# A change to a kernel

A Trainium2 kernel in Tile for eight cores. Each change is traced through the code before it is run; then its result is given, and at the end why.

## The inputs

From the reference program:

~~~python
kernel_name = 'mk_adj_preln_d1_adj_256_38f256'
_drawn_inputs = setup_float32
def setup_float32(seed: int = 0):
    np.random.seed(seed)
    _w = jnp.asarray
    def _rec_inputs():
        import jax
        import jax.numpy as jnp
        _gk = jax.random.key(0)
        x = -0.0005207 + 1.001 * jax.random.normal(jax.random.fold_in(_gk, 1), (8192, 256), jnp.float32)
        _w = (1.0 + jnp.arange(8192, dtype=jnp.float32)) ** -0.5
        _w = _w / _w.mean()
        _pij = jnp.clip(0.000488281 * _w[:, None] * _w[None, :], 0.0, 1.0)
        _a = jax.random.uniform(jax.random.fold_in(_gk, 2), (8192, 8192)) < _pij
        _a = jnp.logical_or(_a, jnp.eye(8192, dtype=bool))
        _af = _a.astype(jnp.float32)
        adj = _af
        return x, adj
    x, adj = _rec_inputs()
    def _L0_gnn_setup():
        import jax, jax.numpy as jnp
        import numpy as np
        N = 8192
        F = 256
        NEG_INF = -9000000000000000.0
        ALPHA = 0.2
        THRESH = 1e-06
        key = jax.random.key(0)
        k1, k2, k3, k4 = jax.random.split(key, 4)
        x = jax.random.normal(k1, (N, F), jnp.float32)
        h0 = jax.random.normal(k2, (N, F), jnp.float32)
        limit = float(np.sqrt(6.0 / (2 * F + 1)) * 1.414)
        a = jax.random.uniform(k3, (2 * F, 1), jnp.float32, -limit, limit)
        temp = jnp.zeros((5,), jnp.float32)
        adj = jax.random.bernoulli(k4, 0.005, (N, N)).astype(jnp.float32)
        adj = jnp.maximum(adj, jnp.eye(N, dtype=jnp.float32))
        return {'x': x, 'h0': h0, 'a': a, 'temp': temp, 'adj': adj, 'l': 1}
    _L0_gnn_all = _L0_gnn_setup()
    _L0_gnn_in = {k: v for k, v in _L0_gnn_all.items() if k in ('h0', 'a', 'temp', )}
    del _L0_gnn_all
    return {
        "x": x,
        "adj": adj,
        "L0_gnn_h0": _L0_gnn_in["h0"],
        "L0_gnn_a": _L0_gnn_in["a"],
        "L0_gnn_temp": _L0_gnn_in["temp"],
    }
def setup_float32(seed=0):
    import zlib
    import numpy as np
    out = dict(_drawn_inputs(seed))
    spreads = {'L0_gnn_temp': (0.0, 0.8)}
    factors = {}
    for name, (base, spread) in spreads.items():
        noise = np.random.default_rng([zlib.crc32(name.encode()), seed]).standard_normal(out[name].shape)
        drawn = base * np.exp(spread * noise) if base else spread * noise
        out[name] = jnp.asarray(drawn.astype(out[name].dtype))
    for name, factor in factors.items():
        out[name] = (out[name] * factor).astype(out[name].dtype)
    return out
def setup_inputs():
    return {k: jnp.asarray(v).astype(jnp.bfloat16) for k, v in setup_float32(0).items()}
~~~

## The kernel

This version passes the check below.

~~~python
from contextlib import ExitStack
import numpy as np
import ml_dtypes
from concourse import mybir
BF = mybir.dt.bfloat16
F32 = mybir.dt.float32
A = mybir.AluOpType
AF = mybir.ActivationFunctionType
NA = 3
THRESH = 1e-6
EPS = 1e-5
POOL_G = (1, 3)
def input_shard_spec():
    c8 = ("core_a", "core_b", "hbm")
    return {"adj": (c8, None), "x": (c8, None), "L0_gnn_h0": (c8, None)}
def kernel(tc, ins, outs):
    nc = tc.nc
    adj, x, h0 = ins["adj"], ins["x"], ins["L0_gnn_h0"]
    a_in, temp = ins["L0_gnn_a"], ins["L0_gnn_temp"]
    out = outs[0]
    groups = [list(range(8))]
    p = np.arange(128)
    ident_d = nc.inline_tensor(np.eye(128).astype(ml_dtypes.bfloat16), name="c_ident")
    jm = np.zeros((128, 132), np.float32)
    jm[:, :128] = (p[:, None] % 32 == p[None, :] % 32)
    jm[:, 128:] = (p[:, None] // 32 == np.arange(4)[None, :])
    jm_d = nc.inline_tensor(jm, name="c_jm")
    adjv = adj.rearrange("(qi pb ii par) (R q c) -> par pb q ii qi R c", qi=4, pb=4, ii=32, par=2, R=8, q=4)
    def rows(t):
        return t.rearrange("(q pb jj par) f -> q jj pb (par f)", q=4, pb=4, jj=32, par=2)
    xv, h0v = rows(x), rows(h0)
    outv = out.rearrange("(R q pb jj par) f -> par pb q jj R f", R=8, q=4, pb=4, jj=32, par=2)
    xs = ExitStack()
    with tc.sbuf_pool(name="p0", bufs=1) as p0, tc.sbuf_pool(name="pw", bufs=1) as pw, tc.sbuf_pool(name="pm", bufs=1) as pm:
        hm = p0.tile([128, 8, 257], BF, name="hm")
        featA = p0.tile([128, 8, NA, 256], BF, name="featA")
        sm = p0.tile([128, 64], F32, name="sm")
        coe, Ds, invD = sm[:, 0:5], sm[:, 8:16], sm[:, 16:24]
        c2p, hc1, k0, nc3, gam = (sm[:, i:i + 1] for i in range(24, 29))
        c1c = sm[:, 1:2]
        kap, fs = sm[:, 32:40], sm[:, 40:48]
        DT = p0.tile([128, 8, 2], F32, name="DT")
        D2 = p0.tile([128, 8, 8], BF, name="D2")
        ucol = p0.tile([128, 8, 4], F32, name="ucol")
        c32 = p0.tile([128, 2], F32, name="c32")
        s2sb = p0.tile([128, 128], F32, name="s2sb")
        zz = p0.tile([128, 8, 5], F32, name="zz")
        Wt = [pw.tile([128, 32, 128, 2], BF, name=f"W{b}", offset=b * 16384) for b in range(8)]
        hoff = 7 * 16384
        O_ST, O_MX, O_H = 0, 12288, 20480 + 1024
        O_R = O_H + 32896
        O_SQ = O_R + 4096
        def ht(shape, dt, name, off):
            return pw.tile(shape, dt, name=name, offset=hoff + off)
        h_all = pm.tile([128, 8, 8, 257], BF, name="h_all", offset=O_H)
        r_row = pm.tile([128, 8, 256], BF, name="r_row", offset=O_R)
        rr = r_row[:].rearrange("p R c -> p (R c)")
        with tc.psum_pool(name="acc", bufs=2) as accp, tc.psum_pool(name="s2p", bufs=2) as s2p:
            with tc.collective(replica_groups=groups, shared_outs=[r_row[:], h_all[:], featA[:]], sems=4) as c1:
                xt = ht([128, 4, 2, 256], BF, "xt", 0)
                for q in range(4):
                    eng = nc.sync if q % 2 == 0 else nc.scalar
                    eng.dma_start(out=xt[32 * q:32 * q + 32].rearrange("p pb par f -> p pb (par f)"), in_=xv[q])
                ident = ht([128, 128], BF, "ident", 12288)
                nc.gpsimd.dma_start(ident[:], ident_d[:])
                jt = ht([128, 132], F32, "jt", 12288 + 256)
                nc.gpsimd.dma_start(jt[:], jm_d[:])
                a_sb = ht([128, 4], BF, "a_sb", 13120)
                nc.gpsimd.dma_start(a_sb[:], a_in.rearrange("(w p) o -> p (w o)", w=4, p=128))
                tb = ht([128, 5], BF, "tb", 13152)
                nc.gpsimd.dma_start(tb[:], temp[:].partition_broadcast(128))
                nc.vector.memset(c32[:, 0:1], 1.0 / 32)
                nc.vector.memset(c32[:, 1:2], EPS)
                h = ht([128, 8, 256], BF, "h", 4096)
                stats = ht([128, 8, 6], F32, "stats", 13184)
                mv = ht([128, 8, 2], F32, "mv", 13376)
                rstd = ht([128, 8], F32, "rstd", 13440)
                nmr = ht([128, 8], F32, "nmr", 13472)
                for k in range(8):
                    nc.vector.bn_stats(stats[:, k], xt[:, k % 4, k // 4])
                    nc.vector.bn_aggr(mv[:, k], stats[:, k])
                nc.scalar.activation(rstd[:], mv[:, :, 1], AF.Ln, bias=c32[:, 1:2])
                nc.scalar.activation(rstd[:], rstd[:], AF.Exp, scale=-0.5)
                nc.vector.scalar_tensor_tensor(nmr[:], mv[:, :, 0], -1.0, rstd[:], A.mult, A.mult)
                for k in range(8):
                    if k >= 4:
                        nc.scalar.activation(h[:, k], xt[:, k % 4, k // 4], AF.Relu, scale=rstd[:, k:k + 1], bias=nmr[:, k:k + 1])
                    else:
                        nc.vector.tensor_scalar(h[:, k], xt[:, k % 4, k // 4], mv[:, k, 0:1], rstd[:, k:k + 1], A.subtract, A.mult)
                nc.vector.tensor_scalar(h[:, 0:4], h[:, 0:4], 0.0, None, A.max)
                hT = ht([128, 2, 8, 128], BF, "hT", 8192)
                with tc.psum_pool(name="hps", bufs=1) as hps:
                    for fc in range(2):
                        tp = hps.tile([128, 8, 128], BF, name=f"tp{fc}")
                        for k in range(8):
                            nc.tensor.transpose(tp[:, k], h[:, k, fc * 128:(fc + 1) * 128], ident[:])
                        if fc == 0:
                            nc.vector.tensor_copy(hT[:, fc], tp[:])
                        else:
                            nc.scalar.copy(hT[:, fc], tp[:])
                    rps = hps.tile([128, 256], F32, name="rps")
                    fu = hps.tile([128, 48], F32, name="fu")
                    hTq = hT[:].rearrange("f c (par pb) (q jj) -> f c q pb jj par", par=2, q=4)
                    for q in range(4):
                        for fc in range(2):
                            nc.tensor.matmul(
                                rps[32 * q:32 * q + 32, :],
                                a_sb[:, 2 + fc:3 + fc].broadcast_to([128, 32]),
                                hTq[:, fc, q],
                                start=(fc == 0), stop=(fc == 1),
                            )
                    rmine = ht([128, 256], BF, "rmine", 13504)
                    nc.scalar.activation(rmine[:], rps[:], AF.Exp, scale=0.8)
                    c1.remote_dma_broadcast_einops(r_row[:], rmine[:], remote_sem=c1.sems[0], repeat="R p c -> S p R c")
                    c1.wait_inc(c1.sems[0], 16, acquire=[r_row[:]])
                    fps = fu[:, 0:16].rearrange("p (k w) -> p k w", w=2)
                    for k in range(8):
                        for fc in range(2):
                            nc.tensor.matmul(fps[:, k], hT[:, fc, k], a_sb[:, fc::2], start=(fc == 0), stop=(fc == 1))
                    fsb = ht([128, 8, 2], F32, "fsb", 14016)
                    nc.vector.tensor_copy(fsb[:], fps)
                    mk = ht([128, 8, 4], F32, "mk", 14080)
                    nc.vector.tensor_tensor(
                        mk[:], fsb[:, :, 0:1].broadcast_to([128, 8, 4]),
                        jt[:, 128:132].unsqueeze(1).broadcast_to([128, 8, 4]), A.mult,
                    )
                    ups = fu[:, 16:48]
                    nc.tensor.matmul(ups, jt[:, 0:128], mk[:].rearrange("p a b -> p (a b)"), start=True, stop=True)
                    nc.scalar.activation(ucol[:].rearrange("p a b -> p (a b)"), ups, AF.Exp, scale=-0.8)
                    D = Ds
                    nc.scalar.activation(D, fsb[:, :, 1], AF.Exp, scale=0.2)
                    nc.vector.tensor_copy(hm[:, :, 256], D)
                    for k in range(8):
                        nc.scalar.activation(hm[:, k, 0:256], h[:, k], AF.Copy, scale=D[:, k:k + 1])
                    for hh in range(2):
                        c1.remote_dma_broadcast_einops(
                            h_all[:, :, 4 * hh:4 * hh + 4], hm[:, 4 * hh:4 * hh + 4],
                            remote_sem=c1.sems[1 + hh], repeat="R p k f -> S p R k f",
                        )
                        c1.wait_inc(c1.sems[1 + hh], 16, acquire=[h_all[:, :, 4 * hh:4 * hh + 4]])
                    nc.scalar.activation(invD, fsb[:, :, 1], AF.Exp, scale=-0.2)
                    nc.scalar.activation(coe, tb[:], AF.Exp, scale=-1.0)
                    nc.vector.tensor_scalar(coe, coe, 1.0, None, A.add)
                    nc.vector.reciprocal(coe, coe)
                    c0c, c2c, c3c = sm[:, 0:1], sm[:, 2:3], sm[:, 3:4]
                    nc.vector.tensor_scalar(c2p, c2c, -1.0, 1.0, A.mult, A.add)
                    nc.vector.tensor_scalar(hc1, c1c, 0.5, None, A.mult)
                    nc.vector.tensor_scalar(nc3, c3c, -1.0, None, A.mult)
                    omc1 = sm[:, 29:30]
                    nc.vector.tensor_scalar(omc1, c1c, -1.0, 1.0, A.mult, A.add)
                    nc.vector.tensor_tensor(k0, omc1, c0c, A.mult)
                    nc.vector.tensor_tensor(gam, omc1, k0, A.subtract)
                    nc.vector.tensor_scalar(DT[:, :, 0], D, THRESH, None, A.mult)
                    nc.vector.tensor_scalar(DT[:, :, 1], D, -THRESH, None, A.mult)
                for hh in range(2):
                    nc.scalar.activation(D2[:, :, 4 * hh:4 * hh + 4], h_all[:, :, 4 * hh:4 * hh + 4, 256], AF.Square)
                ph2p = xs.enter_context(tc.psum_pool(name="ph2", bufs=1))
                for b in range(8):
                    par_i, pb_i = b // 4, b % 4
                    W = Wt[b]
                    Wf = W[:].rearrange("p k i t -> p k (i t)").bitcast(F32)
                    halves = ((0, 1024), (1024, 2048)) if b == 0 else ((0, 2048),)
                    sts = []
                    for g in range(4):
                        n = 4 * b + g
                        st = pm.tile([128, 2048], BF, name=f"st{n % 3}", offset=O_ST + 4096 * (n % 3))
                        for q in range(4):
                            nc.sync.dma_start(out=st[32 * q:32 * q + 32].rearrange("p (R c) -> p R c", R=8), in_=adjv[par_i, pb_i, q][:, g])
                        mx = pm.tile([128, 2048], BF, name=f"mx{n % 2}", offset=O_MX + 4096 * (n % 2))
                        eng = nc.gpsimd if g in POOL_G else nc.vector
                        for lo, hi in halves:
                            nc.vector.tensor_scalar(mx[:, lo:hi], rr[:, lo:hi], ucol[:, b, g:g + 1], None, A.max)
                            eng.tensor_tensor(st[:, lo:hi], st[:, lo:hi], mx[:, lo:hi], A.mult)
                            nc.vector.transpose(
                                Wf[:, lo // 64:hi // 64, 32 * g:32 * g + 32],
                                st[:, lo:hi].bitcast(F32).rearrange("p (k j) -> p k j", j=32),
                            )
                    acc = accp.tile([128, 257], F32, name="acc")
                    n = 0
                    for R in range(8):
                        for par in range(2):
                            for pb in range(4):
                                nc.tensor.matmul(
                                    acc[:], W[:, 4 * R + pb, :, par], h_all[:, R, 4 * par + pb, :],
                                    start=(n == 0), stop=(n == 63),
                                )
                                n += 1
                    s2 = s2p.tile([128, 132], F32, name="s2")
                    nr = 1 if b == 6 else 4
                    for r0 in range(0, 8, nr):
                        i = (r0 // nr) % 2
                        if b == 6:
                            sq = pm.tile([128, 4 * nr, 128, 2], BF, name=f"sqs{i}", offset=O_SQ + 2048 * i)
                        elif b == 7:
                            sq = pm.tile([128, 4 * nr, 128, 2], BF, name=f"sqe{i}", offset=8192 * i)
                        else:
                            sq = ht([128, 4 * nr, 128, 2], BF, f"sq{i}", 8192 * i)
                        nc.scalar.activation(sq[:], W[:, 4 * r0:4 * r0 + 4 * nr], AF.Square)
                        for R in range(r0, r0 + nr):
                            for par in range(2):
                                for pb in range(4):
                                    nc.tensor.matmul(
                                        s2[32 * pb:32 * pb + 32, 0:128],
                                        D2[:, R, 4 * par + pb:4 * par + pb + 1].broadcast_to([128, 32]),
                                        sq[:, 4 * (R - r0) + pb, :, par],
                                        start=(R == 0 and par == 0), stop=(R == 7 and par == 1),
                                    )
                    nc.scalar.copy(s2sb[:], s2[:, 0:128])
                    nc.tensor.matmul(s2[:, 128:129], s2sb[:], c32[:, 0:1], start=True, stop=True, skip_group_check=True)
                    zr, S2n, cD, tm, zD = (zz[:, b, i:i + 1] for i in range(5))
                    nc.vector.reciprocal(zr, acc[:, 256:257])
                    nc.vector.tensor_scalar(S2n, s2[:, 128:129], zr, zr, A.mult, A.mult)
                    nc.gpsimd.tensor_scalar(cD, S2n, -0.5, c2p, A.mult, A.add)
                    nc.gpsimd.tensor_tensor(zD, zr, Ds[:, b:b + 1], A.mult)
                    ft = acc[:, 0:256]
                    hb = hm[:, b, 0:256]
                    nc.scalar.activation(hb, hb, AF.Copy, scale=cD)
                    nc.vector.scalar_tensor_tensor(ft, acc[:, 0:256], zD, hb, A.mult, A.add)
                    nc.vector.tensor_scalar(hb, ft, DT[:, b, 0:1], DT[:, b, 1:2], A.min, A.max)
                    nc.vector.tensor_tensor(hb, ft, hb, A.subtract)
                    nc.gpsimd.tensor_scalar(tm, S2n, hc1, k0, A.mult, A.add)
                    nc.gpsimd.tensor_tensor(kap[:, b:b + 1], tm, invD[:, b:b + 1], A.mult)
                    nc.gpsimd.tensor_scalar(tm, tm, nc3, c1c, A.mult, A.add)
                    nc.gpsimd.tensor_tensor(fs[:, b:b + 1], tm, zr, A.mult)
                    if b == NA - 1:
                        c1.remote_dma_broadcast_einops(featA[:], hm[:, 0:NA, 0:256], remote_sem=c1.sems[3], repeat="R p k f -> S p R k f")
                        c1.wait_inc(c1.sems[3], 16, acquire=[featA[:]])
            NB = 8 - NA
            featB = pm.tile([128, 8, NB, 256], BF, name="featB", offset=0)
            with tc.collective(replica_groups=groups, shared_outs=[featB[:]], sems=1) as c2:
                c2.remote_dma_broadcast_einops(featB[:], hm[:, NA:8, 0:256], remote_sem=c2.sems[0], repeat="R p k f -> S p R k f")
                c2.wait_inc(c2.sems[0], 16, acquire=[featB[:]])
            og = [pm.tile([128, 8, 256], BF, name=f"og{b}", offset=O_H + 4096 * b) for b in range(8)]
            base = pm.tile([128, 4, 2, 256], BF, name="base", offset=O_R)
            h0t = pm.tile([128, 4, 2, 256], BF, name="h0t", offset=O_SQ)
            for q in range(4):
                nc.sync.dma_start(out=base[32 * q:32 * q + 32].rearrange("p pb par f -> p pb (par f)"), in_=xv[q])
                nc.sync.dma_start(out=h0t[32 * q:32 * q + 32].rearrange("p pb par f -> p pb (par f)"), in_=h0v[q])
            for b in range(8):
                tmp = pm.tile([128, 256], F32, name="tmp", offset=20480)
                nc.vector.scalar_tensor_tensor(tmp[:], hm[:, b, 0:256], kap[:, b:b + 1], base[:, b % 4, b // 4], A.mult, A.add)
                nc.vector.scalar_tensor_tensor(base[:, b % 4, b // 4], h0t[:, b % 4, b // 4], gam, tmp[:], A.mult, A.add)
            ph2 = [ph2p.tile([128, 2, 256], F32, name=f"ph{i}") for i in range(4)]
            with tc.collective(replica_groups=groups, shared_outs=[o[:] for o in og], sems=8) as c3:
                for b in range(8):
                    for R in range(8):
                        for k in range(NA):
                            nc.tensor.matmul(
                                ph2[b // 2][:, b % 2], Wt[b][:, 4 * R + k % 4, :, k // 4], featA[:, R, k],
                                start=(R == 0 and k == 0 and b % 2 == 0), stop=False, skip_group_check=True,
                            )
                for b in range(8):
                    for R in range(8):
                        for k in range(NB):
                            kk = NA + k
                            nc.tensor.matmul(
                                ph2[b // 2][:, b % 2], Wt[b][:, 4 * R + kk % 4, :, kk // 4], featB[:, R, k],
                                start=False, stop=(R == 7 and k == NB - 1), skip_group_check=True,
                            )
                    nc.vector.scalar_tensor_tensor(base[:, b % 4, b // 4], ph2[b // 2][:, b % 2], fs[:, b:b + 1], base[:, b % 4, b // 4], A.mult, A.add)
                    c3.remote_dma_broadcast_einops(og[b][:], base[:, b % 4, b // 4], remote_sem=c3.sems[b], repeat="R p f -> S p R f")
                    c3.wait_inc(c3.sems[b], 16, acquire=[og[b][:]])
                    for q in range(4):
                        eng = (nc.sync, nc.scalar)[q % 2]
                        eng.dma_start(out=outv[b // 4, b % 4, q], in_=og[b][32 * q:32 * q + 32])
            xs.close()
~~~

## The check

Each version is built for the chip and then run in the instruction-level simulator with its race detector on. The run must end, and the outputs must be finite and agree with the reference within bounds. A version can fail by a data race, a semaphore race, a deadlock, NaN or inf, wrong values, a read of memory that it has not written, or a refusal by the build. The simulator fills memory that was never written with NaN and refuses most reads of bytes that still belong to an earlier tile. Tile gives a tile its slot at its first write; tiles of one tag take their slots in the order in which the code first writes them, while other ready work may be reordered; a deadlock over slots is found when the kernel is built.

## Change 1, to the kernel above

~~~diff
--- before.py
+++ after.py
@@ -32,7 +32,7 @@
     outv = out.rearrange("(R q pb jj par) f -> par pb q jj R f", R=8, q=4, pb=4, jj=32, par=2)
     xs = ExitStack()
     with tc.sbuf_pool(name="p0", bufs=1) as p0, tc.sbuf_pool(name="pw", bufs=1) as pw, tc.sbuf_pool(name="pm", bufs=1) as pm:
-        hm = p0.tile([128, 8, 257], BF, name="hm")
+        hm = p0.tile([128, 8, 258], BF, name="hm")
         featA = p0.tile([128, 8, NA, 256], BF, name="featA")
         sm = p0.tile([128, 64], F32, name="sm")
         coe, Ds, invD = sm[:, 0:5], sm[:, 8:16], sm[:, 16:24]
@@ -46,17 +46,17 @@
         s2sb = p0.tile([128, 128], F32, name="s2sb")
         zz = p0.tile([128, 8, 5], F32, name="zz")
         Wt = [pw.tile([128, 32, 128, 2], BF, name=f"W{b}", offset=b * 16384) for b in range(8)]
-        hoff = 7 * 16384
+        hoff = 6 * 16384
         O_ST, O_MX, O_H = 0, 12288, 20480 + 1024
-        O_R = O_H + 32896
+        O_R = O_H + 33024
         O_SQ = O_R + 4096
         def ht(shape, dt, name, off):
             return pw.tile(shape, dt, name=name, offset=hoff + off)
-        h_all = pm.tile([128, 8, 8, 257], BF, name="h_all", offset=O_H)
+        h_all = pm.tile([128, 8, 8, 258], BF, name="h_all", offset=O_H)
         r_row = pm.tile([128, 8, 256], BF, name="r_row", offset=O_R)
         rr = r_row[:].rearrange("p R c -> p (R c)")
         with tc.psum_pool(name="acc", bufs=2) as accp, tc.psum_pool(name="s2p", bufs=2) as s2p:
-            with tc.collective(replica_groups=groups, shared_outs=[r_row[:], h_all[:], featA[:]], sems=4) as c1:
+            with tc.collective(replica_groups=groups, shared_outs=[r_row[:], h_all[:], featA[:]], sems=6) as c1:
                 xt = ht([128, 4, 2, 256], BF, "xt", 0)
                 for q in range(4):
                     eng = nc.sync if q % 2 == 0 else nc.scalar
@@ -76,28 +76,33 @@
                 mv = ht([128, 8, 2], F32, "mv", 13376)
                 rstd = ht([128, 8], F32, "rstd", 13440)
                 nmr = ht([128, 8], F32, "nmr", 13472)
-                for k in range(8):
-                    nc.vector.bn_stats(stats[:, k], xt[:, k % 4, k // 4])
-                    nc.vector.bn_aggr(mv[:, k], stats[:, k])
-                nc.scalar.activation(rstd[:], mv[:, :, 1], AF.Ln, bias=c32[:, 1:2])
-                nc.scalar.activation(rstd[:], rstd[:], AF.Exp, scale=-0.5)
-                nc.vector.scalar_tensor_tensor(nmr[:], mv[:, :, 0], -1.0, rstd[:], A.mult, A.mult)
-                for k in range(8):
-                    if k >= 4:
-                        nc.scalar.activation(h[:, k], xt[:, k % 4, k // 4], AF.Relu, scale=rstd[:, k:k + 1], bias=nmr[:, k:k + 1])
-                    else:
-                        nc.vector.tensor_scalar(h[:, k], xt[:, k % 4, k // 4], mv[:, k, 0:1], rstd[:, k:k + 1], A.subtract, A.mult)
-                nc.vector.tensor_scalar(h[:, 0:4], h[:, 0:4], 0.0, None, A.max)
+                for hh in range(2):
+                    ks = slice(4 * hh, 4 * hh + 4)
+                    for k in range(4 * hh, 4 * hh + 4):
+                        nc.vector.bn_stats(stats[:, k], xt[:, k % 4, k // 4])
+                        nc.vector.bn_aggr(mv[:, k], stats[:, k])
+                    nc.scalar.activation(rstd[:, ks], mv[:, ks, 1], AF.Ln, bias=c32[:, 1:2])
+                    nc.scalar.activation(rstd[:, ks], rstd[:, ks], AF.Exp, scale=-0.5)
+                    nc.vector.scalar_tensor_tensor(nmr[:, ks], mv[:, ks, 0], -1.0, rstd[:, ks], A.mult, A.mult)
+                    for k in range(4 * hh, 4 * hh + 4):
+                        if hh == 0 or k == 7:
+                            nc.scalar.activation(h[:, k], xt[:, k % 4, k // 4], AF.Relu, scale=rstd[:, k:k + 1], bias=nmr[:, k:k + 1])
+                        else:
+                            nc.vector.tensor_scalar(h[:, k], xt[:, k % 4, k // 4], mv[:, k, 0:1], rstd[:, k:k + 1], A.subtract, A.mult)
+                            nc.vector.tensor_scalar(h[:, k], h[:, k], 0.0, None, A.max)
                 hT = ht([128, 2, 8, 128], BF, "hT", 8192)
                 with tc.psum_pool(name="hps", bufs=1) as hps:
-                    for fc in range(2):
-                        tp = hps.tile([128, 8, 128], BF, name=f"tp{fc}")
-                        for k in range(8):
-                            nc.tensor.transpose(tp[:, k], h[:, k, fc * 128:(fc + 1) * 128], ident[:])
-                        if fc == 0:
-                            nc.vector.tensor_copy(hT[:, fc], tp[:])
-                        else:
-                            nc.scalar.copy(hT[:, fc], tp[:])
+                    tps = [hps.tile([128, 8, 128], BF, name=f"tp{fc}") for fc in range(2)]
+                    for hh in range(2):
+                        for fc in range(2):
+                            tp = tps[hh]
+                            for k in range(4):
+                                nc.tensor.transpose(tp[:, 4 * fc + k], h[:, 4 * hh + k, fc * 128:(fc + 1) * 128], ident[:])
+                            src = tp[:, 4 * fc:4 * fc + 4]
+                            if fc == 0:
+                                nc.vector.tensor_copy(hT[:, fc, 4 * hh:4 * hh + 4], src)
+                            else:
+                                nc.scalar.copy(hT[:, fc, 4 * hh:4 * hh + 4], src)
                     rps = hps.tile([128, 256], F32, name="rps")
                     fu = hps.tile([128, 48], F32, name="fu")
                     hTq = hT[:].rearrange("f c (par pb) (q jj) -> f c q pb jj par", par=2, q=4)
@@ -131,13 +136,13 @@
                     nc.scalar.activation(D, fsb[:, :, 1], AF.Exp, scale=0.2)
                     nc.vector.tensor_copy(hm[:, :, 256], D)
                     for k in range(8):
-                        nc.scalar.activation(hm[:, k, 0:256], h[:, k], AF.Copy, scale=D[:, k:k + 1])
-                    for hh in range(2):
+                        nc.vector.tensor_scalar(hm[:, k, 0:256], h[:, k], D[:, k:k + 1], None, A.mult)
+                    for hh in range(4):
                         c1.remote_dma_broadcast_einops(
-                            h_all[:, :, 4 * hh:4 * hh + 4], hm[:, 4 * hh:4 * hh + 4],
+                            h_all[:, :, 2 * hh:2 * hh + 2], hm[:, 2 * hh:2 * hh + 2],
                             remote_sem=c1.sems[1 + hh], repeat="R p k f -> S p R k f",
                         )
-                        c1.wait_inc(c1.sems[1 + hh], 16, acquire=[h_all[:, :, 4 * hh:4 * hh + 4]])
+                        c1.wait_inc(c1.sems[1 + hh], 16, acquire=[h_all[:, :, 2 * hh:2 * hh + 2]])
                     nc.scalar.activation(invD, fsb[:, :, 1], AF.Exp, scale=-0.2)
                     nc.scalar.activation(coe, tb[:], AF.Exp, scale=-1.0)
                     nc.vector.tensor_scalar(coe, coe, 1.0, None, A.add)
@@ -152,8 +157,7 @@
                     nc.vector.tensor_tensor(gam, omc1, k0, A.subtract)
                     nc.vector.tensor_scalar(DT[:, :, 0], D, THRESH, None, A.mult)
                     nc.vector.tensor_scalar(DT[:, :, 1], D, -THRESH, None, A.mult)
-                for hh in range(2):
-                    nc.scalar.activation(D2[:, :, 4 * hh:4 * hh + 4], h_all[:, :, 4 * hh:4 * hh + 4, 256], AF.Square)
+                nc.scalar.activation(D2[:], h_all[:, :, :, 256], AF.Square)
                 ph2p = xs.enter_context(tc.psum_pool(name="ph2", bufs=1))
                 for b in range(8):
                     par_i, pb_i = b // 4, b % 4
@@ -163,10 +167,14 @@
                     sts = []
                     for g in range(4):
                         n = 4 * b + g
-                        st = pm.tile([128, 2048], BF, name=f"st{n % 3}", offset=O_ST + 4096 * (n % 3))
+                        if b < 6 and n % 7 < 4:
+                            st = pw.tile([128, 2048], BF, name=f"sw{n % 7}", offset=7 * 16384 + 4096 * (n % 7))
+                        else:
+                            i = n % 7 - 4 if b < 6 else n % 3
+                            st = pm.tile([128, 2048], BF, name=f"st{i}", offset=O_ST + 4096 * i)
                         for q in range(4):
                             nc.sync.dma_start(out=st[32 * q:32 * q + 32].rearrange("p (R c) -> p R c", R=8), in_=adjv[par_i, pb_i, q][:, g])
-                        mx = pm.tile([128, 2048], BF, name=f"mx{n % 2}", offset=O_MX + 4096 * (n % 2))
+                        mx = pm.tile([128, 2048], BF, name=f"mx{g in POOL_G}", offset=O_MX + 4096 * (g in POOL_G))
                         eng = nc.gpsimd if g in POOL_G else nc.vector
                         for lo, hi in halves:
                             nc.vector.tensor_scalar(mx[:, lo:hi], rr[:, lo:hi], ucol[:, b, g:g + 1], None, A.max)
@@ -177,11 +185,11 @@
                             )
                     acc = accp.tile([128, 257], F32, name="acc")
                     n = 0
-                    for R in range(8):
-                        for par in range(2):
+                    for par in range(2):
+                        for R in range(8):
                             for pb in range(4):
                                 nc.tensor.matmul(
-                                    acc[:], W[:, 4 * R + pb, :, par], h_all[:, R, 4 * par + pb, :],
+                                    acc[:], W[:, 4 * R + pb, :, par], h_all[:, R, 4 * par + pb, 0:257],
                                     start=(n == 0), stop=(n == 63),
                                 )
                                 n += 1
@@ -193,6 +201,8 @@
                             sq = pm.tile([128, 4 * nr, 128, 2], BF, name=f"sqs{i}", offset=O_SQ + 2048 * i)
                         elif b == 7:
                             sq = pm.tile([128, 4 * nr, 128, 2], BF, name=f"sqe{i}", offset=8192 * i)
+                        elif b == 5:
+                            sq = pw.tile([128, 4 * nr, 128, 2], BF, name=f"sq5{i}", offset=7 * 16384 + 8192 * i)
                         else:
                             sq = ht([128, 4 * nr, 128, 2], BF, f"sq{i}", 8192 * i)
                         nc.scalar.activation(sq[:], W[:, 4 * r0:4 * r0 + 4 * nr], AF.Square)
@@ -223,8 +233,8 @@
                     nc.gpsimd.tensor_scalar(tm, tm, nc3, c1c, A.mult, A.add)
                     nc.gpsimd.tensor_tensor(fs[:, b:b + 1], tm, zr, A.mult)
                     if b == NA - 1:
-                        c1.remote_dma_broadcast_einops(featA[:], hm[:, 0:NA, 0:256], remote_sem=c1.sems[3], repeat="R p k f -> S p R k f")
-                        c1.wait_inc(c1.sems[3], 16, acquire=[featA[:]])
+                        c1.remote_dma_broadcast_einops(featA[:], hm[:, 0:NA, 0:256], remote_sem=c1.sems[5], repeat="R p k f -> S p R k f")
+                        c1.wait_inc(c1.sems[5], 16, acquire=[featA[:]])
             NB = 8 - NA
             featB = pm.tile([128, 8, NB, 256], BF, name="featB", offset=0)
             with tc.collective(replica_groups=groups, shared_outs=[featB[:]], sems=1) as c2:
~~~

### Trace

1. Hunks in order.
- `hm` widens from 257 to 258 columns per block.
- `hoff` moves the scratch from W7's range to W6's. `O_R` grows by 128, `h_all` becomes `[128, 8, 8, 258]`, and `sems=4` becomes `sems=6`.
- The layer norm is split into halves `hh`. ReLU work moves between ScalarE and VectorE.
- Transposes now fill `tps[hh]`, both `fc` in one bank, with copies of four blocks.
- `hm` scaling moves to VectorE. The broadcast becomes four pieces of two blocks on `sems[1..4]`.
- `D2` becomes one Square.
- `st` uses `sw0..3` in W7's range for `b < 6`. `mx` is indexed by `g in POOL_G`.
- The `acc` loop order becomes par, R, pb, with `h_all[..., 0:257]`.
- For `b == 5`, `sq5{i}` lies in W7's range.
- `featA` uses `sems[5]`.

2. Space is near the limit, so bytes are added.
- p0: hm 8·258·2 = 4128, featA 12288, sm 256, DT 64, D2 128, ucol 128, c32 8 (32 padded), s2sb 512, zz 160. This gives 17696.
- pw: 8·16384 = 131072.
- pm: O_H 21504 + 33024 = 54528 = O_R, + 4096 = 58624 = O_SQ, + 4096 = 62720.
- Total 211488, against about 208 KiB usable by the Trainium skill's SBUF page. It fits by about 1,300 bytes.
- `og` ends at O_H + 32768, below O_R, and `O_H + 33024` equals `O_R` exactly.

3. Who writes each column of the wider `hm`? Before the broadcast the writers are `nc.vector.tensor_copy(hm[:, :, 256], D)`, which fills column 256, and `nc.vector.tensor_scalar(hm[:, k, 0:256], ...)` for k = 0..7, which fills columns 0 to 255. Column 257 has no writer at this point. Later writers use `hb = hm[:, b, 0:256]`, so they never reach it either. No memset touches `hm`, and `hm` is a fresh tile in p0 with bufs=1.

4. Is column 257 read? The broadcast source is `hm[:, 2 * hh:2 * hh + 2]`, with no slice on the last axis, so it covers columns 0 to 257.
- hh = 0 reads blocks 0 and 1, which includes `hm[:, 0, 257]` and `hm[:, 1, 257]`.
- hh = 1 reads `hm[:, 2..3, 257]`.
- hh = 3 reads `hm[:, 6..7, 257]`.

Each piece therefore takes two never-written bf16 values per partition, which the simulator holds as NaN. In the old code 257 columns were exactly the written ones. This is a read of unwritten bytes on every schedule and on every core.

5. Does the value go further? It lands in `h_all[:, R, k, 257]`. The matmul takes `0:257`, `D2` takes index 256, and the featA and featB sends take `0:256`. The NaN therefore stops in `h_all` and reaches no output. A fault, if reported, is reported at the send itself, as a read of memory never written, not at the output.

6. Semaphores. The indices are 0 for r_row, `1 + hh` = 1, 2, 3, 4 for h_all, and 5 for featA, six in all. Each has one broadcast and one `wait_inc(..., 16, ...)`. The acquired slices 0:2, 2:4, 4:6 and 6:8 cover all eight blocks, and none is shared. `D2` reads all eight blocks and so depends on all four acquires.

7. Halved norm. For hh = 0, k = 0..3 go to ScalarE Relu using `nmr`. For hh = 1, k = 4, 5, 6 go to VectorE as subtract, mult, then max in place, and k = 7 goes to ScalarE. Every `h[:, k]` is written once in final form, and `rstd[:, ks]` and `nmr[:, ks]` are written before use in each half. `D[:, k:k + 1]` is a legal fp32 per-partition scalar for `hm`.

8. Transposes. `tps[0]` slots 0..3 hold fc = 0 of k 0..3, and slots 4..7 hold fc = 1. The copies go to `hT[:, fc, 4*hh:4*hh+4]`, so all sixteen blocks land in the layout `hTq` expects. Each tile is 2048 bytes, one bank. With rps and fu, hps takes four banks, and acc plus s2p take four, for eight in all. PE writing slots 4..7 while VectorE reads 0..3 is the same bank, but Tile's bank tracker orders it. The transposes never accumulate, so cleared bits do no harm.

9. Scratch in W6's range. The ht tiles end at 14080 + 128 = 14208, under 16384. `sq0` and `sq1` (8192 bytes each) are used for b = 0..4 and fill that range. W6 is first written at b = 6, after them in code order. For b = 5 the squares are in W7's range, so W6 can start.

10. W7's range as staging.
- b = 0: n = 0..3 takes sw0..3.
- b = 1: n = 4, 5, 6 take st0..2 and n = 7 takes sw0.
- b = 5: n = 20..23 gives n % 7 = 6, 0, 1, 2, so st2, sw0, sw1, sw2.

sq5 is written by a Square over W5, whose transposes read those sw tiles first, and sw3 was last used at n = 17. W7 is written at b = 7, after sq5's matmuls. Each first write follows the older tiles in code order, and no wait cycle appears. For b = 6 and 7, n % 3 reuses st0..2 in order.

11. The `mx` index equals `n % 2` for g = 0..3, so only the name changes. `sqe1` ends at 16384 over st and mx0, as the ranges allowed before. Summing par outermost still gives 64 terms with start at n = 0 and stop at 63.

12. Weighing: spaces, banks, semaphores and overlapping ranges close. What stands is step 4: the four broadcasts send `hm[..., 257]`, which nothing writes. It is met on every schedule, before the first adjacency block is multiplied. The doubt is whether a plain copy whose NaN is never used is reported. The check names a read of unwritten memory as a failure, so the forecast is that it stops there.

Verdict before the run: it reads memory that it has not written, or goes out of bounds (chance of passing: 30 in 100).

### Result

The version read memory that it had not written, or went out of bounds.

~~~text
concourse.bass_interp.WorkerFailure: Worker process crashed during simulation: 1 (exit code 1), 5 (exit code 1), 6 (exit code 1), 7 (exit code 1), 8 (exit code 1)
Worker 1 raised RuntimeError: Attempt to read data for sbuf tensor hm_103 (id: 6) accessed memory that's partially uninitialized
(The other workers' errors are in this exception's `raised`, and on stderr.)
~~~

## Trying a fix

Step 4 of the trace found it: the unsliced source hm[:, 2 * hh:2 * hh + 2] reads column 257 of each block, and the message's partially uninitialized hm_103 is that tile. Writing the column before the sends supplies the missing bytes.

~~~diff
--- before.py
+++ after.py
@@ -136,4 +136,5 @@
                     nc.scalar.activation(D, fsb[:, :, 1], AF.Exp, scale=0.2)
                     nc.vector.tensor_copy(hm[:, :, 256], D)
+                    nc.vector.memset(hm[:, :, 257], 0.0)
                     for k in range(8):
                         nc.vector.tensor_scalar(hm[:, k, 0:256], h[:, k], D[:, k:k + 1], None, A.mult)
~~~

Columns 0 to 255, 256 and now 257 are all written before any of the four sends, and Tile orders the sends after the memset. No tile, bank or semaphore is added, so the total stays at 211488 bytes. The zeros reach no matmul, since that reads 0:257. The remaining risk is a fault that the early stop hid, in the scratch moved into W6's range or the staging in W7's, whose orders hold when recounted. Chance of passing: 88 in 100.

The patched version passed the check.

The run confirms that writing column 257 before the sends is enough for the check, and that the early stop hid no second fault in the simulator; the patched version was not run on a chip. The patch only quiets the check: the zeros travel to `h_all` and no later line reads them. It gives up no part of the change and adds one small write. Slicing both sides of the sends to `0:257` is another place to mend, untried.

## Why change 1 failed

The check's stated rule decides it: memory never written must not be the source of a broadcast like these four, even when nobody uses the value copied. In the passing kernel the tile had 257 columns, all written before the sends, so an unsliced source was safe.

On a chip, by the code, the sends would copy leftover bytes into a column nobody reads: only the checker objects (not run).

The trace in hindsight. The forecast was right, and step 4 decided it, with step 3 supplying the missing writer. Step 5 correctly found that the bytes reach no output.

Step 12's "before the first adjacency block is multiplied" holds for the matmul into `acc`, which reads `h_all`. The elementwise multiply of `st` by `mx` needs `r_row` and `ucol`, not these sends, so nothing printed orders those two.

The result settles step 12's doubt: a copy of unused, unwritten bytes is reported. The patched version keeps the offsets, six semaphores and W7 staging and passes, which agrees with steps 2 and 6 to 11 in the simulator, though no run tested those parts alone.

To carry over. When a tile is widened by a padding column, check that every read that takes that column in, such as an unsliced broadcast source, finds it written, even if no later consumer uses it.
